# A change to a kernel

A Trainium2 kernel in Tile for eight cores. Each change is traced through the code before it is run; then its result is given, and at the end why.

## The inputs

From the reference program:

~~~python
kernel_name = 'mk_seq_preln_d1_jaxref_r8_0c5eb3'
~~~

The reference program's inputs, by name, type and shape, before any split over the cores:

~~~text
L0_attn_x: bfloat16 [32, 256, 128]
L0_attn_Wq: bfloat16 [128, 128]
L0_attn_Wk: bfloat16 [128, 128]
L0_attn_Wv: bfloat16 [128, 128]
L0_attn_Wo: bfloat16 [128, 128]
L0_ffn_gate_kernel: bfloat16 [128, 16]
L0_ffn_gate_bias: bfloat16 [16]
L0_ffn_w_gate: bfloat16 [16, 128, 64]
L0_ffn_w_up: bfloat16 [16, 128, 64]
L0_ffn_w_down: bfloat16 [16, 64, 128]
L0_ffn_sw_gate: bfloat16 [128, 128]
L0_ffn_sw_up: bfloat16 [128, 128]
L0_ffn_sw_down: bfloat16 [128, 128]
~~~

## The kernel

This version passes the check below.

~~~python
import ml_dtypes
import numpy as np
import concourse.bass as bass
import concourse.tile as tile
from concourse import mybir
from concourse.libnrt import PhysicalAddress, get_dma_mask_from_physical, logical_to_physical_core_id
from concourse.kernels.custom_comms.operand import DstId, remote_transfer
BF = mybir.dt.bfloat16
FH = mybir.dt.float16
F32 = mybir.dt.float32
ALU = mybir.AluOpType
ACTF = mybir.ActivationFunctionType
AX = mybir.AxisListType
DVE_HEADS = 5
ENG = mybir.EngineType
CORES = ("core_a", "core_b", "hbm")
def input_shard_spec():
    return {"L0_attn_x": (CORES, None, None)}
def _tables():
    ident = np.eye(128, dtype=np.float32)
    p = np.arange(128)[:, None] % 64
    up = (np.arange(128)[:, None] >= 64)
    i = np.arange(64)[None, :]
    own = (i >= p).astype(np.float32)
    nxt = (p > i).astype(np.float32)
    m0 = np.concatenate([np.where(up, nxt, own), np.where(up, own, nxt)], 1)
    m1 = np.concatenate([np.where(up, 0.0, own), np.where(up, own, nxt)], 1)
    heads = (((np.arange(128)[:, None] // 8) % 4) == np.arange(4)[None, :]).astype(np.float32)
    tie = np.broadcast_to(np.arange(16) * -1.2e-7, (128, 16)).astype(np.float32)
    return (np.concatenate([ident, m0, m1], 1).astype(ml_dtypes.bfloat16), ident.astype(np.float16),
            np.concatenate([heads, tie], 1).astype(np.float32))
def kernel(tc, ins, outs):
    nc = tc.nc
    out = outs[0]
    x = ins["L0_attn_x"]
    tb_b, tb_h, tb_f = _tables()
    table_b = nc.inline_tensor(tb_b, "table_b")
    table_h = nc.inline_tensor(tb_h, "table_h")
    table_f = nc.inline_tensor(tb_f, "table_f")
    comb_dram = nc.dram_tensor("comb_dram", [2, 16, 512], BF)
    from contextlib import ExitStack
    with ExitStack() as es:
        const = es.enter_context(tc.sbuf_pool(name="const", bufs=1))
        work = es.enter_context(tc.sbuf_pool(name="work", bufs=2))
        big = es.enter_context(tc.psum_pool(name="big", bufs=2))
        acc = es.enter_context(tc.psum_pool(name="acc", bufs=2))
        tr = es.enter_context(tc.psum_pool(name="tr", bufs=2))
        nc.scalar.preload_act_table_set("natural_log_exp_and_others")
        xs = const.tile([128, 8, 128], BF, name="xs")
        xv = x[:, :, :].rearrange("b (p k) c -> p b k c", k=2)
        xb = xs[:].rearrange("p (b k) c -> p b k c", k=2)
        wn = const.tile([128, 4, 128], BF, name="wn")
        cb_t = const.tile([128, 384], BF, name="cb_t")
        idh = const.tile([128, 128], FH, name="idh")
        cf = const.tile([128, 20], F32, name="cf")
        W = {nm: ins["L0_attn_W" + nm][:, :] for nm in "qkvo"}
        nc.sync.dma_start(out=xb[:, 0], in_=xv[:, 0])
        nc.scalar.dma_start(out=cb_t[:], in_=table_b[:, :])
        nc.gpsimd.dma_start(out=idh[:], in_=table_h[:, :])
        nc.sync.dma_start(out=wn[:, 0, :], in_=W["q"])
        nc.scalar.dma_start(out=wn[:, 1, :], in_=W["k"])
        nc.gpsimd.dma_start(out=xb[:, 2], in_=xv[:, 2])
        nc.sync.dma_start(out=xb[:, 1], in_=xv[:, 1])
        nc.scalar.dma_start(out=wn[:, 2, :], in_=W["v"])
        nc.gpsimd.dma_start(out=xb[:, 3], in_=xv[:, 3])
        nc.sync.dma_start(out=cf[:], in_=table_f[:, :])
        nc.sync.dma_start(out=wn[:, 3, :], in_=W["o"])
        gk = const.tile([128, 16], BF, name="gk")
        nc.sync.dma_start(out=gk[:], in_=ins["L0_ffn_gate_kernel"][:, :])
        gb = const.tile([128, 16], BF, name="gb")
        nc.sync.dma_start(out=gb[:], in_=ins["L0_ffn_gate_bias"][:].partition_broadcast(128))
        wg = const.tile([128, 9, 128], BF, name="wg")
        wu = const.tile([128, 9, 128], BF, name="wu")
        wd = const.tile([128, 9, 128], BF, name="wd")
        for w, a, bnm in ((wg, "w_gate", "sw_gate"), (wu, "w_up", "sw_up")):
            nc.sync.dma_start(out=w[:, 0:8, :].rearrange("p a (e m) -> p (a e) m", e=2),
                              in_=ins["L0_ffn_" + a][:, :, :].rearrange("e h m -> h e m"))
            nc.sync.dma_start(out=w[:, 8, :], in_=ins["L0_ffn_" + bnm][:, :])
        nc.sync.dma_start(out=wd[:, 0:8, :], in_=ins["L0_ffn_w_down"][:, :, :].flatten_outer_dims().rearrange("(a p) h -> p a h", p=128))
        nc.sync.dma_start(out=wd[:, 8, :], in_=ins["L0_ffn_sw_down"][:, :])
        idb = cb_t[:, 0:128]
        msk = cb_t[:, 128:384].rearrange("p (k f) -> p k f", k=2)
        vz = const.tile([128, 4, 2, 16, 9], FH, name="vz")
        vf = const.tile([128, 8, 16, 9], FH, name="vf")
        zero = const.tile([128, 512], BF, name="zero")
        bias = const.tile([128, 16], F32, name="bias")
        kc = const.tile([128, 4], F32, name="kc")
        nc.vector.memset(kc[:, 0:2], 1e-5)
        nc.vector.memset(kc[:, 2:4], -0.5)
        nc.vector.memset(vf[:, :, :, 8], 1.0)
        nc.vector.memset(zero[:], 0.0)
        nc.gpsimd.memset(vz[0:64, :, 1], 0.0)
        nc.gpsimd.memset(vz[64:128, :, 0], 0.0)
        xn = const.tile([128, 8, 128], FH, name="xn")
        xnT = const.tile([128, 1024], FH, name="xnT")
        kT = const.tile([128, 1024], FH, name="kT")
        qT = const.tile([128, 1024], FH, name="qT")
        qm = const.tile([128, 4, 1024], FH, name="qm")
        wt = const.tile([128, 4, 128], BF, name="wt")
        x1 = const.tile([128, 8, 128], F32, name="x1")
        xn2T = const.tile([128, 8, 128], FH, name="xn2T")
        lg = const.tile([128, 8, 16], F32, name="lg")
        mine = const.tile([128, 8, 128], BF, name="mine")
        every = [const.tile([128, 8, 512], BF, name="every%d" % k) for k in range(2)]
        scale = float(1.0 / np.sqrt(8.0))
        st_, mv_, rs_ = {}, {}, {}
        def ln_stats(key, src):
            st = work.tile([128, 2, 6], F32, name="st", bufs=3)
            mv = work.tile([128, 2, 2], F32, name="mv", bufs=3)
            for k in range(2):
                nc.vector.bn_stats(out=st[:, k, :], in_=src[:, k, :])
                nc.vector.bn_aggr(out=mv[:, k, :], in_=st[:, k, :])
            mv_[key] = mv
        def ln_rstd(key, pool=False):
            rs = work.tile([128, 2], F32, name="rs", bufs=3)
            mv = mv_[key]
            if pool:
                nc.gpsimd.tensor_tensor(out=rs[:], in0=mv[:, :, 1], in1=kc[:, 0:2], op=ALU.add)
                nc.gpsimd.tensor_tensor(out=rs[:], in0=rs[:], in1=kc[:, 2:4], op=ALU.pow)
            else:
                nc.scalar.activation(out=rs[:], in_=mv[:, :, 1], func=ACTF.Ln, bias=kc[:, 0:1])
                nc.scalar.activation(out=rs[:], in_=rs[:], func=ACTF.Exp, scale=-0.5)
            rs_[key] = rs
        def ln_apply(key, src, dst, eng):
            for k in range(2):
                eng.tensor_scalar(out=dst[:, k, :], in0=src[:, k, :], scalar1=mv_[key][:, k, 0:1], scalar2=rs_[key][:, k:k + 1],
                                  op0=ALU.subtract, op1=ALU.mult)
        def xsb(b):
            return xs[:, 2 * b:2 * b + 2, :]
        def prep0(b):
            ln_stats(("a", b), xsb(b))
        def prep1(b):
            ln_rstd(("a", b))
            ln_apply(("a", b), xsb(b), xn[:, 2 * b:2 * b + 2, :], nc.vector)
        def prep2(b):
            sl = slice(256 * b, 256 * b + 256)
            xp = tr.tile([128, 2, 128], FH, name="xp", tag="tr")
            for k in range(2):
                nc.tensor.transpose(xp[:, k, :], xn[:, 2 * b + k, :], idh[:])
            nc.vector.tensor_copy(out=xnT[:, sl].rearrange("c (p k) -> c p k", k=2), in_=xp[:].rearrange("c k p -> c p k"))
        def prep3(b):
            sl = slice(256 * b, 256 * b + 256)
            qk = acc.tile([128, 2, 256], F32, name="qk", tag="acc")
            for k in range(2):
                nc.tensor.matmul(qk[:, k, :], lhsT=wt[:, k, :], rhs=xnT[:, sl], start=True, stop=True)
            nc.scalar.copy(out=qT[:, sl], in_=qk[:, 0, :])
            if b < 1:
                nc.vector.tensor_copy(out=kT[:, sl], in_=qk[:, 1, :])
            else:
                nc.scalar.copy(out=kT[:, sl], in_=qk[:, 1, :])
            for j in range(4):
                eng = nc.vector
                eng.tensor_scalar(out=qm[:, j, sl], in0=qT[:, sl], scalar1=cf[:, j:j + 1], scalar2=None, op0=ALU.mult)
        def prep4(b):
            vp = tr.tile([128, 2, 16, 8], F32, name="vp", tag="tr")
            for k in range(2):
                t = 2 * b + k
                nc.tensor.matmul(vp[:, k].rearrange("p h d -> p (h d)"), lhsT=xnT[:, 128 * t:128 * t + 128], rhs=wt[:, 2, :], start=True, stop=True)
            nc.scalar.copy(out=vf[:, 2 * b:2 * b + 2, :, 0:8].rearrange("p t h d -> p (t h) d"), in_=vp[:].rearrange("p t h d -> p (t h) d"))
            nc.gpsimd.tensor_copy(out=vz[0:64, b, 0], in_=vf[0:64, 2 * b])
            nc.gpsimd.tensor_copy(out=vz[64:128, b, 1], in_=vf[64:128, 2 * b])
        o_, pt_, s_ = {}, {}, {}
        def score(u):
            t, rr = u // 2, u % 2
            hf = t % 2
            s = big.tile([128, 2, 4, 128], F32, name="s", tag="big")
            s_[u] = s
            for r2 in range(2):
                r = 2 * rr + r2
                rows = slice(32 * r, 32 * r + 32)
                nc.tensor.matmul(s[0:64, r2, :, :], lhsT=kT[rows, 128 * t:128 * t + 64],
                                 rhs=qm[rows, :, 128 * t:128 * t + 128], start=True, stop=True, tile_position=(32 * r, 0))
                lo = 128 * t + (128 if hf == 0 else 64)
                base = qm[rows, :, lo:lo + 64]
                rhs = bass.AP(base.tensor, base.offset, [base.ap[0], base.ap[1], [-64 if hf == 0 else 0, 2], base.ap[2]])
                nc.tensor.matmul(s[64:128, r2, :, :].rearrange("p j (k i) -> p j k i", k=2), lhsT=kT[rows, 128 * t + 64:128 * t + 128],
                                 rhs=rhs, start=True, stop=True, tile_position=(32 * r, 64))
        def prob(u):
            hf = (u // 2) % 2
            pt = work.tile([128, 8, 128], BF, name="pt", bufs=4)
            pt_[u] = pt
            nc.scalar.activation(out=pt[:], in_=s_[u][:].rearrange("p r j c -> p (r j) c"), func=ACTF.Exp, scale=scale)
            mk = msk[:, hf, :].unsqueeze(1)
            for eng, a, n in ((nc.vector, 0, DVE_HEADS), (nc.gpsimd, DVE_HEADS, 8 - DVE_HEADS)):
                if n:
                    eng.tensor_tensor(out=pt[:, a:a + n, :], in0=pt[:, a:a + n, :], in1=mk.to_broadcast([128, n, 128]), op=ALU.mult)
        def values(u):
            t, rr = u // 2, u % 2
            b, hf = t // 2, t % 2
            if u % 4 == 0:
                o = acc.tile([128, 2, 16, 9], F32, name="o", tag="acc")
                o_[b] = o
                nc.tensor.matmul(o[:].rearrange("p t h d -> p (t h d)"), lhsT=zero[:, 0:128], rhs=zero[:, 0:288], start=True, stop=False, skip_group_check=True)
            o, pt = o_[b], pt_[u]
            for k in range(8):
                h = 8 * rr + k
                if hf == 0:
                    nc.tensor.matmul(o[0:64, :, h, :], lhsT=pt[:, k, 0:64], rhs=vz[:, b, :, h, :], start=False, stop=False, skip_group_check=True)
                    nc.tensor.matmul(o[64:128, 0, h, :], lhsT=pt[:, k, 64:128], rhs=vf[:, t, h, :], start=False, stop=True, skip_group_check=True)
                else:
                    nc.tensor.matmul(o[:, 1, h, :], lhsT=pt[:, k, :], rhs=vf[:, t, h, :], start=False, stop=True, skip_group_check=True)
        hold = {}
        def post0(b):
            o = o_[b]
            rl = work.tile([128, 2, 16], F32, name="rl")
            nc.vector.reciprocal(out=rl[:], in_=o[:, :, :, 8])
            on = work.tile([128, 2, 16, 8], FH, name="on")
            nc.vector.tensor_tensor(out=on[:].rearrange("p t h d -> p (t h) d"), in0=o[:, :, :, 0:8].rearrange("p t h d -> p (t h) d"),
                                    in1=rl[:].rearrange("p t h -> p (t h)").unsqueeze(2).to_broadcast([128, 32, 8]), op=ALU.mult)
            hold["on", b] = on
        def post1(b):
            on = hold["on", b]
            op = tr.tile([128, 2, 128], FH, name="op", tag="tr")
            for k in range(2):
                nc.tensor.transpose(op[:, k, :], on[:, k].rearrange("p h d -> p (h d)"), idh[:])
            oT = work.tile([128, 2, 128], FH, name="oT")
            nc.scalar.copy(out=oT[:], in_=op[:])
            hold["oT", b] = oT
        def post2(b):
            ap = tr.tile([128, 2, 128], F32, name="ap", tag="tr")
            od = hold["oT", b][:].rearrange("c t p -> c (t p)").rearrange("c (p k) -> c k p", k=2)
            for k in range(2):
                nc.tensor.matmul(ap[:, k, :], lhsT=od[:, k, :], rhs=wt[:, 3, :], start=True, stop=True)
            xb1 = x1[:, 2 * b:2 * b + 2, :]
            nc.vector.tensor_tensor(out=xb1, in0=ap[:], in1=xsb(b), op=ALU.add)
            ln_stats(("f", b), xb1)
        def post3(b):
            ln_rstd(("f", b), pool=(b == 3))
            xn2 = work.tile([128, 2, 128], FH, name="xn2")
            ln_apply(("f", b), x1[:, 2 * b:2 * b + 2, :], xn2, nc.vector)
            hold["xn2", b] = xn2
        def post4(b):
            xn2 = hold["xn2", b]
            xp2 = tr.tile([128, 2, 128], FH, name="xp2", tag="tr")
            for k in range(2):
                nc.tensor.transpose(xp2[:, k, :], xn2[:, k, :], idh[:])
            nc.vector.tensor_copy(out=xn2T[:, 2 * b:2 * b + 2, :], in_=xp2[:])
        def post5(b):
            lp = tr.tile([128, 2, 16], F32, name="lp", tag="tr")
            for k in range(2):
                nc.tensor.matmul(lp[:, k, :], lhsT=xn2T[:, 2 * b + k, :], rhs=gk[:], start=True, stop=True)
            lb = lg[:, 2 * b:2 * b + 2, :]
            if b == 3:
                nc.scalar.activation(out=lb, in_=lp[:], func=ACTF.Tanh, scale=0.5)
                nc.vector.tensor_scalar(out=lb, in0=lb, scalar1=0.5, scalar2=0.5, op0=ALU.mult, op1=ALU.add)
            else:
                nc.scalar.activation(out=lb, in_=lp[:], func=ACTF.Exp, scale=-1.0)
                nc.vector.tensor_scalar(out=lb, in0=lb, scalar1=1.0, scalar2=None, op0=ALU.add)
                nc.vector.reciprocal(out=lb, in_=lb)
        cbs = {}
        def router(hb):
            T = 4
            e = lg[:, 4 * hb:4 * hb + 4, :]
            sc = work.tile([128, T, 16], F32, name="sc")
            nc.vector.tensor_tensor(out=sc[:], in0=e, in1=bias[:].unsqueeze(1).to_broadcast([128, T, 16]), op=ALU.add)
            s2 = sc[:].rearrange("p t (g k) -> p (t g) k", k=2)
            hi = work.tile([128, T * 8], F32, name="hi")
            ps = work.tile([128, T * 8], F32, name="ps")
            nc.vector.tensor_tensor(out=hi[:], in0=s2[:, :, 0], in1=s2[:, :, 1], op=ALU.max)
            nc.vector.tensor_tensor(out=ps[:], in0=s2[:, :, 0], in1=s2[:, :, 1], op=ALU.add)
            h2 = hi[:].rearrange("p (g k) -> p g k", k=2)
            p2 = ps[:].rearrange("p (g k) -> p g k", k=2)
            gs = work.tile([128, T * 4], F32, name="gs")
            nc.vector.tensor_tensor(out=gs[:], in0=h2[:, :, 0], in1=h2[:, :, 1], op=ALU.add)
            nc.vector.tensor_tensor(out=gs[:], in0=gs[:], in1=p2[:, :, 0], op=ALU.max)
            nc.vector.tensor_tensor(out=gs[:], in0=gs[:], in1=p2[:, :, 1], op=ALU.max)
            g2 = gs[:].rearrange("p (g k) -> p g k", k=2)
            gh = work.tile([128, T * 2], F32, name="gh")
            gl = work.tile([128, T * 2], F32, name="gl")
            nc.vector.tensor_tensor(out=gh[:], in0=g2[:, :, 0], in1=g2[:, :, 1], op=ALU.max)
            nc.vector.tensor_tensor(out=gl[:], in0=g2[:, :, 0], in1=g2[:, :, 1], op=ALU.min)
            gh2 = gh[:].rearrange("p (g k) -> p g k", k=2)
            gl2 = gl[:].rearrange("p (g k) -> p g k", k=2)
            ta = work.tile([128, T], F32, name="ta")
            tb = work.tile([128, T], F32, name="tb")
            nc.vector.tensor_tensor(out=ta[:], in0=gh2[:, :, 0], in1=gh2[:, :, 1], op=ALU.min)
            nc.vector.tensor_tensor(out=tb[:], in0=gl2[:, :, 0], in1=gl2[:, :, 1], op=ALU.max)
            nc.vector.tensor_tensor(out=ta[:], in0=ta[:], in1=tb[:], op=ALU.max)
            gm = work.tile([128, T, 4], F32, name="gm")
            nc.vector.tensor_tensor(out=gm[:], in0=gs[:].rearrange("p (t g) -> p t g", g=4),
                                    in1=ta[:].unsqueeze(2).to_broadcast([128, T, 4]), op=ALU.is_ge)
            mk = work.tile([128, T, 16], F32, name="mk")
            nc.vector.tensor_tensor(out=mk[:].rearrange("p t (g k) -> p (t g) k", k=4), in0=sc[:].rearrange("p t (g k) -> p (t g) k", k=4),
                                    in1=gm[:].rearrange("p t g -> p (t g)").unsqueeze(2).to_broadcast([128, T * 4, 4]), op=ALU.mult)
            t8 = work.tile([128, T, 8], F32, name="t8")
            for t in range(T):
                nc.vector.max(out=t8[:, t, :], in_=mk[:, t, :])
            sm = work.tile([128, T], F32, name="sm")
            nc.vector.tensor_reduce(out=sm[:], in_=t8[:, :, 0:4], axis=AX.X, op=ALU.add)
            nc.vector.tensor_scalar(out=sm[:], in0=sm[:], scalar1=1e-20, scalar2=None, op0=ALU.add)
            nc.vector.reciprocal(out=sm[:], in_=sm[:])
            ge = work.tile([128, T, 16], F32, name="ge")
            nc.vector.tensor_tensor(out=ge[:], in0=mk[:], in1=t8[:, :, 3:4].to_broadcast([128, T, 16]), op=ALU.is_ge)
            nc.vector.scalar_tensor_tensor(out=ge[:], in0=ge[:], scalar=2.5, in1=mk[:], op0=ALU.mult, op1=ALU.mult)
            cw = work.tile([128, 16, T], BF, name="cw")
            nc.vector.tensor_tensor(out=cw[:].rearrange("p e t -> p t e"), in0=ge[:], in1=sm[:].unsqueeze(2).to_broadcast([128, T, 16]), op=ALU.mult)
            cp = tr.tile([64, 128], BF, name="cp", tag="tr")
            nc.tensor.transpose(cp[:], cw[:].rearrange("p e t -> p (e t)"), idb)
            cT = work.tile([64, 128], BF, name="cT")
            nc.vector.tensor_copy(out=cT[:], in_=cp[:])
            nc.sync.dma_start(out=comb_dram[hb].rearrange("e (t p) -> (e t) p", p=128), in_=cT[:])
            cb = const.tile([128, 8, 512], BF, name="cb%d" % hb)
            v = comb_dram[hb].rearrange("(a e) n -> e a n", e=2)
            for s in range(2):
                nc.sync.dma_start(out=cb[64 * s:64 * s + 64, :, :], in_=v[s].unsqueeze(0).to_broadcast([64, 8, 512]))
            cbs[hb] = cb
        gu_, hh_, y_ = {}, {}, {}
        def gate_up(hb, a):
            rhs = xn2T[:, 4 * hb:4 * hb + 4, :].rearrange("p t c -> p (t c)")
            gu = big.tile([128, 2, 512], F32, name="gu", tag="big")
            nc.tensor.matmul(gu[:, 0, :], lhsT=wg[:, a, :], rhs=rhs, start=True, stop=True)
            nc.tensor.matmul(gu[:, 1, :], lhsT=wu[:, a, :], rhs=rhs, start=True, stop=True)
            gu_[hb, a] = gu
        def hidden(hb, a):
            gu = gu_[hb, a]
            sg = work.tile([128, 512], BF, name="sg", bufs=3)
            nc.scalar.activation(out=sg[:], in_=gu[:, 0, :], func=ACTF.Silu)
            hh = work.tile([128, 512], BF, name="hh", bufs=10)
            if a in (1, 3, 5):
                ub = work.tile([128, 512], BF, name="ub")
                nc.scalar.copy(out=ub[:], in_=gu[:, 1, :])
                nc.vector.tensor_tensor(out=hh[:], in0=ub[:], in1=sg[:], op=ALU.mult)
            else:
                nc.vector.tensor_tensor(out=hh[:], in0=gu[:, 1, :], in1=sg[:], op=ALU.mult)
            hh_[hb, a] = hh
        def combine(hb, a):
            hh = hh_[hb, a]
            if a < 8:
                eng = nc.gpsimd if a in (0, 2, 4) else nc.vector
                eng.tensor_tensor(out=hh[:], in0=hh[:], in1=cbs[hb][:, a, :], op=ALU.mult)
        def down(hb, a, first, last):
            if first:
                y = acc.tile([128, 4, 128], F32, name="y", tag="acc")
                y_[hb] = y
                nc.tensor.matmul(y[:].rearrange("p t c -> p (t c)"), lhsT=zero[:, 0:128], rhs=zero[:], start=True, stop=False, skip_group_check=True)
            y, hh = y_[hb], hh_[hb, a]
            for t in range(4):
                nc.tensor.matmul(y[:, t, :], lhsT=hh[:, 128 * t:128 * t + 128], rhs=wd[:, a, :], start=False, stop=last, skip_group_check=True)
            if last:
                nc.vector.tensor_tensor(out=mine[:, 4 * hb:4 * hb + 4, :], in0=y[:], in1=x1[:, 4 * hb:4 * hb + 4, :], op=ALU.add)
        cc = es.enter_context(tc.collective(replica_groups=[list(range(8))], shared_outs=[every[0][:], every[1][:]], sems=2))
        ov = out[:, :, :].rearrange("(r h b) (p k) c -> h p r b (k c)", r=8, h=2, k=2)
        def send(hb):
            src = mine[:, 4 * hb:4 * hb + 4, :]
            flat = src.rearrange("p t c -> p (t c)")
            for arm in tc.SwitchCoreId([ENG.Pool, ENG.SP]):
                rank = arm.logical % 8
                root = logical_to_physical_core_id(arm.logical - rank, arm.node_id_4, trn_type="TRN2")
                if rank:
                    pa = PhysicalAddress.from_phys(root)
                    cc.remote_dma_fused([remote_transfer(dst_ids=[DstId(rid=pa.rid, pnc=pa.pnc)],
                                                         dma_engine_mask=get_dma_mask_from_physical(arm.pa.phys, root),
                                                         remote_sem=cc.sems[hb].sem, src=flat, dst=every[hb][:, rank, :])])
                else:
                    cc.wait_entry_barrier(synchronizes=[])
                    inc = 0
                    for r in range(1, 8):
                        peer = logical_to_physical_core_id(arm.logical + r, arm.node_id_4, trn_type="TRN2")
                        inc += bin(get_dma_mask_from_physical(peer, arm.pa.phys)).count("1")
                    nc.sync.dma_start(out=ov[hb, :, 0], in_=src.rearrange("p (b k) c -> p b (k c)", k=2))
                    cc.wait_inc(cc.sems[hb], inc, acquire=[every[hb][:]])
                    for r in range(1, 8):
                        nc.sync.dma_start(out=ov[hb, :, r], in_=every[hb][:, r, :].rearrange("p (b f) -> p b f", b=2))
        with tc.manual_schedule(engines={ENG.PE, ENG.Activation}):
            wtp = tr.tile([128, 4, 128], BF, name="wtp", tag="tr")
            for k in range(3):
                nc.tensor.transpose(wtp[:, k, :], wn[:, k, :], idb)
            prep0(0)
            prep1(0)
            nc.scalar.copy(out=wt[:, 0:3, :], in_=wtp[:, 0:3, :])
            prep2(0)
            prep3(0)
            prep0(1)
            prep1(1)
            score(0)
            prep2(1)
            prep4(0)
            prob(0)
            score(1)
            prep3(1)
            prob(1)
            prep4(1)
            nc.tensor.transpose(wtp[:, 3, :], wn[:, 3, :], idb)
            nc.scalar.copy(out=wt[:, 3, :], in_=wtp[:, 3, :])
            nc.gpsimd.tensor_add(out=bias[:], in0=cf[:, 4:20], in1=gb[:])
            preps = [prep0, prep1, prep2, prep3, prep4]
            posts = [post0, post1, post2, post3, post4, post5]
            work_at = {}
            for b in (2, 3):
                for k, f in enumerate(preps):
                    work_at.setdefault(4 * (b - 2) + k - (k == 4), []).append((f, b))
            for b in range(4):
                for k, f in enumerate(posts):
                    work_at.setdefault(4 * b + 4 + k, []).append((f, b))
            order = (8, 1, 3, 5, 0, 2, 4, 6, 7)
            moe = [(hb, a) for hb in range(2) for a in order]
            LAG = 5
            gi = [0]
            def gate_next():
                if gi[0] < len(moe):
                    gate_up(*moe[gi[0]])
                    gi[0] += 1
            for u in range(16):
                if u > 1:
                    prob(u)
                if u + 2 < 16:
                    score(u + 2)
                else:
                    gate_next()
                if u > 0:
                    values(u - 1)
                for f, b in work_at.get(u, []):
                    f(b)
                if u == 14:
                    router(0)
            for i in range(len(moe) + LAG):
                if i == 0:
                    values(15)
                if i < len(moe):
                    hidden(*moe[i])
                    gate_next()
                for f, b in work_at.get(16 + i, []):
                    f(b)
                if i == 5:
                    router(1)
                if i >= LAG:
                    hb, a = moe[i - LAG]
                    combine(hb, a)
                    down(hb, a, a == order[0], a == order[-1])
                    if a == order[-1]:
                        send(hb)
~~~

## The check

Each version is built for the chip and then run in the instruction-level simulator with its race detector on. The run must end, and the outputs must be finite and agree with the reference within bounds. A version can fail by a data race, a semaphore race, a deadlock, NaN or inf, wrong values, a read of memory that it has not written, or a refusal by the build. The simulator fills memory that was never written with NaN and refuses most reads of bytes that still belong to an earlier tile. Tile gives a tile its slot at its first write; tiles of one tag take their slots in the order in which the code first writes them, while other ready work may be reordered; a deadlock over slots is found when the kernel is built. The race detector takes semaphore waits and drains, with what follows from them, as order. Queue order serves between TensorE's matmuls and transposes, except in the row-tile case below; on another engine it does not order a compute instruction's write after an earlier compute instruction's read, whatever the distance. It also counts as data races, when nothing orders them, two engines on one PSUM bank and 32-partition quadrant, reads included; two matmuls from different row tiles of one tiling mode into one bank and quadrant; and two Pool instructions in which different Q7 cores both read or both write the same 16 partitions, the cores being counted from each operand's start partition. A wait on an engine's compute instruction covers its earlier compute instructions. Most reads of SBUF or PSUM bytes last written under another tensor's name are refused, padding included.

## Change 1, to the kernel above

~~~diff
--- before.py
+++ after.py
@@ -127,38 +127,45 @@
                                   op0=ALU.subtract, op1=ALU.mult)
         def xsb(b):
             return xs[:, 2 * b:2 * b + 2, :]
-        def prep0(b):
+        hold = {}
+        def p_stats(b):
             ln_stats(("a", b), xsb(b))
-        def prep1(b):
+        def p_rstd(b):
             ln_rstd(("a", b))
+        def p_apply(b):
             ln_apply(("a", b), xsb(b), xn[:, 2 * b:2 * b + 2, :], nc.vector)
-        def prep2(b):
+        def p_tr(b):
+            xp = tr.tile([128, 2, 128], FH, name="xp", tag="tr")
+            for k in range(2):
+                nc.tensor.transpose(xp[:, k, :], xn[:, 2 * b + k, :], idh[:])
+            hold["xp", b] = xp
+        def p_xnT(b):
             sl = slice(256 * b, 256 * b + 256)
-            xp = tr.tile([128, 2, 128], FH, name="xp", tag="tr")
-            for k in range(2):
-                nc.tensor.transpose(xp[:, k, :], xn[:, 2 * b + k, :], idh[:])
-            nc.vector.tensor_copy(out=xnT[:, sl].rearrange("c (p k) -> c p k", k=2), in_=xp[:].rearrange("c k p -> c p k"))
-        def prep3(b):
+            nc.vector.tensor_copy(out=xnT[:, sl].rearrange("c (p k) -> c p k", k=2), in_=hold["xp", b][:].rearrange("c k p -> c p k"))
+        def p_qk(b):
             sl = slice(256 * b, 256 * b + 256)
             qk = acc.tile([128, 2, 256], F32, name="qk", tag="acc")
             for k in range(2):
                 nc.tensor.matmul(qk[:, k, :], lhsT=wt[:, k, :], rhs=xnT[:, sl], start=True, stop=True)
-            nc.scalar.copy(out=qT[:, sl], in_=qk[:, 0, :])
-            if b < 1:
-                nc.vector.tensor_copy(out=kT[:, sl], in_=qk[:, 1, :])
-            else:
-                nc.scalar.copy(out=kT[:, sl], in_=qk[:, 1, :])
-            for j in range(4):
-                eng = nc.vector
-                eng.tensor_scalar(out=qm[:, j, sl], in0=qT[:, sl], scalar1=cf[:, j:j + 1], scalar2=None, op0=ALU.mult)
-        def prep4(b):
+            hold["qk", b] = qk
+        def p_v(b):
             vp = tr.tile([128, 2, 16, 8], F32, name="vp", tag="tr")
             for k in range(2):
                 t = 2 * b + k
                 nc.tensor.matmul(vp[:, k].rearrange("p h d -> p (h d)"), lhsT=xnT[:, 128 * t:128 * t + 128], rhs=wt[:, 2, :], start=True, stop=True)
-            nc.scalar.copy(out=vf[:, 2 * b:2 * b + 2, :, 0:8].rearrange("p t h d -> p (t h) d"), in_=vp[:].rearrange("p t h d -> p (t h) d"))
+            hold["vp", b] = vp
+        def p_qT(b):
+            nc.scalar.copy(out=qT[:, 256 * b:256 * b + 256], in_=hold["qk", b][:, 0, :])
+        def p_kT(b, eng):
+            eng(out=kT[:, 256 * b:256 * b + 256], in_=hold["qk", b][:, 1, :])
+        def p_vf(b):
+            nc.scalar.copy(out=vf[:, 2 * b:2 * b + 2, :, 0:8].rearrange("p t h d -> p (t h) d"), in_=hold["vp", b][:].rearrange("p t h d -> p (t h) d"))
             nc.gpsimd.tensor_copy(out=vz[0:64, b, 0], in_=vf[0:64, 2 * b])
             nc.gpsimd.tensor_copy(out=vz[64:128, b, 1], in_=vf[64:128, 2 * b])
+        def p_qm(b):
+            sl = slice(256 * b, 256 * b + 256)
+            for j in range(4):
+                nc.vector.tensor_scalar(out=qm[:, j, sl], in0=qT[:, sl], scalar1=cf[:, j:j + 1], scalar2=None, op0=ALU.mult)
         o_, pt_, s_ = {}, {}, {}
         def score(u):
             t, rr = u // 2, u % 2
@@ -175,12 +182,13 @@
                 rhs = bass.AP(base.tensor, base.offset, [base.ap[0], base.ap[1], [-64 if hf == 0 else 0, 2], base.ap[2]])
                 nc.tensor.matmul(s[64:128, r2, :, :].rearrange("p j (k i) -> p j k i", k=2), lhsT=kT[rows, 128 * t + 64:128 * t + 128],
                                  rhs=rhs, start=True, stop=True, tile_position=(32 * r, 64))
-        def prob(u):
-            hf = (u // 2) % 2
+        def expo(u):
             pt = work.tile([128, 8, 128], BF, name="pt", bufs=4)
             pt_[u] = pt
             nc.scalar.activation(out=pt[:], in_=s_[u][:].rearrange("p r j c -> p (r j) c"), func=ACTF.Exp, scale=scale)
-            mk = msk[:, hf, :].unsqueeze(1)
+        def mask(u):
+            pt = pt_[u]
+            mk = msk[:, (u // 2) % 2, :].unsqueeze(1)
             for eng, a, n in ((nc.vector, 0, DVE_HEADS), (nc.gpsimd, DVE_HEADS, 8 - DVE_HEADS)):
                 if n:
                     eng.tensor_tensor(out=pt[:, a:a + n, :], in0=pt[:, a:a + n, :], in1=mk.to_broadcast([128, n, 128]), op=ALU.mult)
@@ -199,8 +207,7 @@
                     nc.tensor.matmul(o[64:128, 0, h, :], lhsT=pt[:, k, 64:128], rhs=vf[:, t, h, :], start=False, stop=True, skip_group_check=True)
                 else:
                     nc.tensor.matmul(o[:, 1, h, :], lhsT=pt[:, k, :], rhs=vf[:, t, h, :], start=False, stop=True, skip_group_check=True)
-        hold = {}
-        def post0(b):
+        def f_norm(b):
             o = o_[b]
             rl = work.tile([128, 2, 16], F32, name="rl")
             nc.vector.reciprocal(out=rl[:], in_=o[:, :, :, 8])
@@ -208,43 +215,55 @@
             nc.vector.tensor_tensor(out=on[:].rearrange("p t h d -> p (t h) d"), in0=o[:, :, :, 0:8].rearrange("p t h d -> p (t h) d"),
                                     in1=rl[:].rearrange("p t h -> p (t h)").unsqueeze(2).to_broadcast([128, 32, 8]), op=ALU.mult)
             hold["on", b] = on
-        def post1(b):
+        def f_otr(b):
             on = hold["on", b]
             op = tr.tile([128, 2, 128], FH, name="op", tag="tr")
             for k in range(2):
                 nc.tensor.transpose(op[:, k, :], on[:, k].rearrange("p h d -> p (h d)"), idh[:])
+            hold["op", b] = op
+        def f_oT(b):
             oT = work.tile([128, 2, 128], FH, name="oT")
-            nc.scalar.copy(out=oT[:], in_=op[:])
+            nc.scalar.copy(out=oT[:], in_=hold["op", b][:])
             hold["oT", b] = oT
-        def post2(b):
+        def f_wo(b):
             ap = tr.tile([128, 2, 128], F32, name="ap", tag="tr")
             od = hold["oT", b][:].rearrange("c t p -> c (t p)").rearrange("c (p k) -> c k p", k=2)
             for k in range(2):
                 nc.tensor.matmul(ap[:, k, :], lhsT=od[:, k, :], rhs=wt[:, 3, :], start=True, stop=True)
+            hold["ap", b] = ap
+        def f_x1(b):
             xb1 = x1[:, 2 * b:2 * b + 2, :]
-            nc.vector.tensor_tensor(out=xb1, in0=ap[:], in1=xsb(b), op=ALU.add)
+            nc.vector.tensor_tensor(out=xb1, in0=hold["ap", b][:], in1=xsb(b), op=ALU.add)
             ln_stats(("f", b), xb1)
-        def post3(b):
-            ln_rstd(("f", b), pool=(b == 3))
+        def f_rstd(b):
+            ln_rstd(("f", b), pool=(b >= 2))
+        def f_apply(b):
             xn2 = work.tile([128, 2, 128], FH, name="xn2")
             ln_apply(("f", b), x1[:, 2 * b:2 * b + 2, :], xn2, nc.vector)
             hold["xn2", b] = xn2
-        def post4(b):
-            xn2 = hold["xn2", b]
+        def f_tr(b):
             xp2 = tr.tile([128, 2, 128], FH, name="xp2", tag="tr")
             for k in range(2):
-                nc.tensor.transpose(xp2[:, k, :], xn2[:, k, :], idh[:])
-            nc.vector.tensor_copy(out=xn2T[:, 2 * b:2 * b + 2, :], in_=xp2[:])
-        def post5(b):
+                nc.tensor.transpose(xp2[:, k, :], hold["xn2", b][:, k, :], idh[:])
+            hold["xp2", b] = xp2
+        def f_xT(b):
+            nc.vector.tensor_copy(out=xn2T[:, 2 * b:2 * b + 2, :], in_=hold["xp2", b][:])
+        def f_lg(b):
             lp = tr.tile([128, 2, 16], F32, name="lp", tag="tr")
             for k in range(2):
                 nc.tensor.matmul(lp[:, k, :], lhsT=xn2T[:, 2 * b + k, :], rhs=gk[:], start=True, stop=True)
+            hold["lp", b] = lp
+        def f_sig(b):
             lb = lg[:, 2 * b:2 * b + 2, :]
-            if b == 3:
-                nc.scalar.activation(out=lb, in_=lp[:], func=ACTF.Tanh, scale=0.5)
+            if b >= 2:
+                nc.scalar.activation(out=lb, in_=hold["lp", b][:], func=ACTF.Tanh, scale=0.5)
+            else:
+                nc.scalar.activation(out=lb, in_=hold["lp", b][:], func=ACTF.Exp, scale=-1.0)
+        def f_sg2(b):
+            lb = lg[:, 2 * b:2 * b + 2, :]
+            if b >= 2:
                 nc.vector.tensor_scalar(out=lb, in0=lb, scalar1=0.5, scalar2=0.5, op0=ALU.mult, op1=ALU.add)
             else:
-                nc.scalar.activation(out=lb, in_=lp[:], func=ACTF.Exp, scale=-1.0)
                 nc.vector.tensor_scalar(out=lb, in0=lb, scalar1=1.0, scalar2=None, op0=ALU.add)
                 nc.vector.reciprocal(out=lb, in_=lb)
         cbs = {}
@@ -253,51 +272,72 @@
             e = lg[:, 4 * hb:4 * hb + 4, :]
             sc = work.tile([128, T, 16], F32, name="sc")
             nc.vector.tensor_tensor(out=sc[:], in0=e, in1=bias[:].unsqueeze(1).to_broadcast([128, T, 16]), op=ALU.add)
+            yield
             s2 = sc[:].rearrange("p t (g k) -> p (t g) k", k=2)
             hi = work.tile([128, T * 8], F32, name="hi")
             ps = work.tile([128, T * 8], F32, name="ps")
             nc.vector.tensor_tensor(out=hi[:], in0=s2[:, :, 0], in1=s2[:, :, 1], op=ALU.max)
+            yield
             nc.vector.tensor_tensor(out=ps[:], in0=s2[:, :, 0], in1=s2[:, :, 1], op=ALU.add)
+            yield
             h2 = hi[:].rearrange("p (g k) -> p g k", k=2)
             p2 = ps[:].rearrange("p (g k) -> p g k", k=2)
             gs = work.tile([128, T * 4], F32, name="gs")
             nc.vector.tensor_tensor(out=gs[:], in0=h2[:, :, 0], in1=h2[:, :, 1], op=ALU.add)
+            yield
             nc.vector.tensor_tensor(out=gs[:], in0=gs[:], in1=p2[:, :, 0], op=ALU.max)
+            yield
             nc.vector.tensor_tensor(out=gs[:], in0=gs[:], in1=p2[:, :, 1], op=ALU.max)
+            yield
             g2 = gs[:].rearrange("p (g k) -> p g k", k=2)
             gh = work.tile([128, T * 2], F32, name="gh")
             gl = work.tile([128, T * 2], F32, name="gl")
             nc.vector.tensor_tensor(out=gh[:], in0=g2[:, :, 0], in1=g2[:, :, 1], op=ALU.max)
+            yield
             nc.vector.tensor_tensor(out=gl[:], in0=g2[:, :, 0], in1=g2[:, :, 1], op=ALU.min)
+            yield
             gh2 = gh[:].rearrange("p (g k) -> p g k", k=2)
             gl2 = gl[:].rearrange("p (g k) -> p g k", k=2)
             ta = work.tile([128, T], F32, name="ta")
             tb = work.tile([128, T], F32, name="tb")
             nc.vector.tensor_tensor(out=ta[:], in0=gh2[:, :, 0], in1=gh2[:, :, 1], op=ALU.min)
+            yield
             nc.vector.tensor_tensor(out=tb[:], in0=gl2[:, :, 0], in1=gl2[:, :, 1], op=ALU.max)
+            yield
             nc.vector.tensor_tensor(out=ta[:], in0=ta[:], in1=tb[:], op=ALU.max)
+            yield
             gm = work.tile([128, T, 4], F32, name="gm")
             nc.vector.tensor_tensor(out=gm[:], in0=gs[:].rearrange("p (t g) -> p t g", g=4),
                                     in1=ta[:].unsqueeze(2).to_broadcast([128, T, 4]), op=ALU.is_ge)
+            yield
             mk = work.tile([128, T, 16], F32, name="mk")
             nc.vector.tensor_tensor(out=mk[:].rearrange("p t (g k) -> p (t g) k", k=4), in0=sc[:].rearrange("p t (g k) -> p (t g) k", k=4),
                                     in1=gm[:].rearrange("p t g -> p (t g)").unsqueeze(2).to_broadcast([128, T * 4, 4]), op=ALU.mult)
+            yield
             t8 = work.tile([128, T, 8], F32, name="t8")
             for t in range(T):
                 nc.vector.max(out=t8[:, t, :], in_=mk[:, t, :])
+            yield
             sm = work.tile([128, T], F32, name="sm")
             nc.vector.tensor_reduce(out=sm[:], in_=t8[:, :, 0:4], axis=AX.X, op=ALU.add)
+            yield
             nc.vector.tensor_scalar(out=sm[:], in0=sm[:], scalar1=1e-20, scalar2=None, op0=ALU.add)
+            yield
             nc.vector.reciprocal(out=sm[:], in_=sm[:])
+            yield
             ge = work.tile([128, T, 16], F32, name="ge")
             nc.vector.tensor_tensor(out=ge[:], in0=mk[:], in1=t8[:, :, 3:4].to_broadcast([128, T, 16]), op=ALU.is_ge)
+            yield
             nc.vector.scalar_tensor_tensor(out=ge[:], in0=ge[:], scalar=2.5, in1=mk[:], op0=ALU.mult, op1=ALU.mult)
+            yield
             cw = work.tile([128, 16, T], BF, name="cw")
             nc.vector.tensor_tensor(out=cw[:].rearrange("p e t -> p t e"), in0=ge[:], in1=sm[:].unsqueeze(2).to_broadcast([128, T, 16]), op=ALU.mult)
+            yield
             cp = tr.tile([64, 128], BF, name="cp", tag="tr")
             nc.tensor.transpose(cp[:], cw[:].rearrange("p e t -> p (e t)"), idb)
             cT = work.tile([64, 128], BF, name="cT")
             nc.vector.tensor_copy(out=cT[:], in_=cp[:])
+            yield
             nc.sync.dma_start(out=comb_dram[hb].rearrange("e (t p) -> (e t) p", p=128), in_=cT[:])
             cb = const.tile([128, 8, 512], BF, name="cb%d" % hb)
             v = comb_dram[hb].rearrange("(a e) n -> e a n", e=2)
@@ -361,68 +401,118 @@
                     cc.wait_inc(cc.sems[hb], inc, acquire=[every[hb][:]])
                     for r in range(1, 8):
                         nc.sync.dma_start(out=ov[hb, :, r], in_=every[hb][:, r, :].rearrange("p (b f) -> p b f", b=2))
-        with tc.manual_schedule(engines={ENG.PE, ENG.Activation}):
+        with tc.manual_schedule(engines={ENG.PE, ENG.Activation, ENG.DVE}):
             wtp = tr.tile([128, 4, 128], BF, name="wtp", tag="tr")
             for k in range(3):
                 nc.tensor.transpose(wtp[:, k, :], wn[:, k, :], idb)
-            prep0(0)
-            prep1(0)
+            p_stats(0)
+            p_rstd(0)
             nc.scalar.copy(out=wt[:, 0:3, :], in_=wtp[:, 0:3, :])
-            prep2(0)
-            prep3(0)
-            prep0(1)
-            prep1(1)
+            p_apply(0)
+            p_tr(0)
+            p_xnT(0)
+            p_qk(0)
+            p_stats(1)
+            p_rstd(1)
+            p_qT(0)
+            p_kT(0, nc.vector.tensor_copy)
+            p_qm(0)
             score(0)
-            prep2(1)
-            prep4(0)
-            prob(0)
             score(1)
-            prep3(1)
-            prob(1)
-            prep4(1)
+            expo(0)
+            p_v(0)
+            p_apply(1)
+            p_tr(1)
+            p_xnT(1)
+            p_qk(1)
+            p_vf(0)
+            p_qT(1)
+            p_kT(1, nc.scalar.copy)
+            mask(0)
+            p_qm(1)
+            p_v(1)
+            expo(1)
             nc.tensor.transpose(wtp[:, 3, :], wn[:, 3, :], idb)
+            p_vf(1)
             nc.scalar.copy(out=wt[:, 3, :], in_=wtp[:, 3, :])
+            mask(1)
             nc.gpsimd.tensor_add(out=bias[:], in0=cf[:, 4:20], in1=gb[:])
-            preps = [prep0, prep1, prep2, prep3, prep4]
-            posts = [post0, post1, post2, post3, post4, post5]
-            work_at = {}
+            act, dve, pe = {}, {}, {}
+            def at(d, step, f, *a):
+                d.setdefault(step, []).append((f, a))
             for b in (2, 3):
-                for k, f in enumerate(preps):
-                    work_at.setdefault(4 * (b - 2) + k - (k == 4), []).append((f, b))
+                z = 4 * (b - 2)
+                at(dve, z, p_stats, b)
+                at(act, z + 1, p_rstd, b)
+                at(dve, z + 2, p_apply, b)
+                at(pe, z + 2, p_tr, b)
+                at(dve, z + 3, p_xnT, b)
+                at(pe, z + 3, p_qk, b)
+                at(pe, z + 3, p_v, b)
+                at(act, z + 4, p_qT, b)
+                at(act, z + 4, p_kT, b, nc.scalar.copy)
+                at(act, z + 4, p_vf, b)
+                at(dve, z + 5, p_qm, b)
             for b in range(4):
-                for k, f in enumerate(posts):
-                    work_at.setdefault(4 * b + 4 + k, []).append((f, b))
+                z = 4 * b
+                at(dve, z + 5, f_norm, b)
+                at(pe, z + 5, f_otr, b)
+                at(act, z + 6, f_oT, b)
+                at(pe, z + 6, f_wo, b)
+                at(dve, z + 7, f_x1, b)
+                at(act, z + 8, f_rstd, b)
+                at(dve, z + 9, f_apply, b)
+                at(pe, z + 9, f_tr, b)
+                at(dve, z + 10, f_xT, b)
+                at(pe, z + 10, f_lg, b)
+                at(act, z + 11, f_sig, b)
+                at(dve, z + 12, f_sg2, b)
+            def run(d, step):
+                for f, a in d.get(step, []):
+                    f(*a)
             order = (8, 1, 3, 5, 0, 2, 4, 6, 7)
             moe = [(hb, a) for hb in range(2) for a in order]
             LAG = 5
             gi = [0]
+            chains = []
+            def drain(n):
+                for _ in range(n):
+                    if chains:
+                        try:
+                            next(chains[0])
+                        except StopIteration:
+                            chains.pop(0)
             def gate_next():
                 if gi[0] < len(moe):
                     gate_up(*moe[gi[0]])
                     gi[0] += 1
             for u in range(16):
                 if u > 1:
-                    prob(u)
+                    expo(u)
                 if u + 2 < 16:
                     score(u + 2)
                 else:
                     gate_next()
+                run(act, u)
+                run(dve, u)
+                if u > 1:
+                    mask(u)
                 if u > 0:
                     values(u - 1)
-                for f, b in work_at.get(u, []):
-                    f(b)
-                if u == 14:
-                    router(0)
+                run(pe, u)
             for i in range(len(moe) + LAG):
+                u = 16 + i
                 if i == 0:
                     values(15)
                 if i < len(moe):
                     hidden(*moe[i])
                     gate_next()
-                for f, b in work_at.get(16 + i, []):
-                    f(b)
-                if i == 5:
-                    router(1)
+                run(act, u)
+                run(dve, u)
+                if i in (0, 8):
+                    chains.append(router(i // 8))
+                drain(9)
+                run(pe, u)
                 if i >= LAG:
                     hb, a = moe[i - LAG]
                     combine(hb, a)
~~~

### Trace

1. The diff in order.
- The prep functions are split into p_stats, p_rstd, p_apply, p_tr, p_xnT, p_qk, p_v, p_qT, p_kT, p_vf and p_qm. They touch tags tr and acc, and buffers xn, xnT, qT, kT, qm, vf and vz.
- prob becomes expo and mask (pt).
- The posts become f_norm through f_sg2 (tags tr and work, buffers x1, xn2T, lg).
- The Pool rstd and the Tanh form now cover b >= 2.
- router becomes a generator with yields, driven by drain(9).
- manual_schedule gains ENG.DVE.
- The prologue is reordered, with p_v(0) ahead of p_tr(1).
- work_at becomes the tables act, dve and pe. Each u step now runs expo, score or gate_next, act, dve, mask, values, pe.
- router(0) moves to i=0 and router(1) to i=8.

2. Prologue slots of tag tr (two slots). wtp holds one until `nc.scalar.copy(out=wt[:, 3, :]...`. xp0 takes the other and p_xnT(0) frees it. vp0 then takes it in p_v(0), and the code writes p_tr(1) before p_vf(0), which frees vp0. Is that a cycle? PE stops at p_tr(1). ACT before p_vf(0) holds p_rstd(1), p_qT(0) and expo(0). expo(0) needs score(0), which PE has already issued and which rests on p_qm(0) from DVE. Nothing in that set needs PE work after p_tr(1), so ACT reaches the vf copy and the slot comes free. xp1 is freed by p_xnT(1), which precedes mask(0) and p_qm(1) on DVE, so vp1 follows.

3. Prologue data. mask(0) needs expo(0). p_qm(1) needs p_qT(1), written earlier. p_vf(1) follows p_v(1). The last wtp transpose writes a region of a tile that is still live. The order of first use is sound.

4. Slots of tag acc. The order of first writes is qk0, qk1, o0 (u=1), qk2 (u=3), o1 (u=5), qk3 (u=7), o2 (u=9), o3 (u=13), y0 (i=5), y1 (i=14). For o1, qk2 is read at act step 4, and o0 is released by f_norm(0) at dve step 5, ahead of values(4). o3 is read at step 17, y0 comes at step 21. No cycle appears.

5. Slots of tag tr in the loop.
- u=9 puts f_tr(0) and f_otr(1) on PE. Their readers f_xT(0) and f_oT(1) run at u=10, before f_lg(0) and f_wo(1).
- u=17 puts f_tr(2) and f_otr(3). At u=18 both are read before the drain allocates cp, and cT's copy frees cp before f_lg(2) and f_wo(3) need both slots.
- The pattern repeats without more than two live tiles.

6. Tag big. score(u+2) follows expo(u), so s(u) has its reader in front. At u=14, gu for moe[0] follows expo(14), and u=15 is alike. At i, hidden(i) reads its gu before gate_next allocates. hh has 10 slots with a lag of 5. mv and rs have 3 slots, and their keys retire in time.

7. The router generator. It has 21 yields, so the 22nd next ends it. With drain(9), i=0 makes 9 calls, i=1 makes 18, and i=2 reaches the end, setting cbs[0]. The first use of cbs[0] is combine(0,1) at i=6. router(1) starts at i=8 and ends at i=10; cbs[1] is first used at i=15. router(0) reads lg of b=1, written by f_sg2(1) at step 16, and run(dve, 16) precedes the append. f_sg2(3) is at 24, which is i=8, also first. These close.

8. Attention data in the loop. score(8) at u=6 needs qm of b=2, written at dve step 5. score(12) at u=10 needs b=3, written at step 9. values(8) at u=9 needs vf of b=2, copied at act step 4. f_norm(3) at 17 follows values(15) at i=0.

9. Data of gate_up. It reads `xn2T[:, 4 * hb:4 * hb + 4, :]`, four tiles from two values of b. For hb=1, the sequence gives moe[0] at u=14, moe[1] at u=15 and moe[i+2] at step i, so moe[9] = (1, 8) comes at i=7, step 23. f_xT(3) is at 12+10 = 22, one step before. That half holds.

10. The same question for hb=0: is xn2T[:, 2:4, :] written before moe[0] at u=14? Its writer is f_xT(1), placed by `at(dve, z + 10, f_xT, b)` with z=4, hence step 14. At u=14 the condition `u + 2 < 16` is false, so `gate_next()` runs and calls gate_up(0, 8). Only afterwards come `run(act, u)` and `run(dve, u)`, where f_xT(1) sits. In the old code post4(1) was at 4+4+4 = 12, two steps earlier.

11. Is there any other writer of those bytes? xn2T is a const tile with one buffer. f_xT(0) at step 10 fills only [:, 0:2, :], so the tile has its slot, yet columns 2 and 3 are bare. Dependencies follow the order of the code, so the matmul is given no read-after-write edge to a later copy. Instead f_xT(1) gets a write-after-read edge and waits for both gate_up matmuls. PE order is manual too. The read therefore always finds unwritten bytes, on every schedule.

12. Consequence. `nc.tensor.matmul(gu[:, 0, :], lhsT=wg[:, a, :], rhs=rhs...` streams 512 columns, and columns 256 to 511 are the simulator's NaN fill. It would go on through Silu into hh and y[:, 2:4] of hb=0. The second gate_up at u=15 comes after f_xT(1) and is clean.

13. Remaining operands. The Pool tensor_tensor calls of f_rstd read SBUF mv, rs and kc only, so no PSUM reaches Pool. All of these are legal. Swapping Exp for Tanh at b=2 computes the same sigmoid.

14. Weighing. No slot cycle was found, and the build has no evident reason to refuse. The certain fault is the first gate_up at u=14, reading half of its moving operand before f_xT(1) writes it. It should be met as a read of never-written memory. The same event could be reported as NaN, which is the second candidate.

Verdict before the run: it reads memory that it has not written, or goes out of bounds (chance of passing: 3 in 100).

### Result

The version read memory that it had not written, or went out of bounds.

~~~text
concourse.bass_interp.WorkerFailure: Worker process crashed during simulation: 1 (exit code 1), 2 (exit code 1), 3 (exit code 1), 4 (exit code 1), 5 (exit code 1), 6 (exit code 1), 7 (exit code 1), 8 (exit code 1)
Worker 1 raised RuntimeError: Attempt to read data for sbuf tensor xn2T_157 (id: 28) accessed memory that's partially uninitialized
(The other workers' errors are in this exception's `raised`, and on stderr.)
~~~

## Trying a fix

Steps 10 and 11 of the trace found this fault: the message's `xn2T_157` is `xn2T`, and "partially uninitialized" matches tiles 2 and 3, unwritten at `gate_up(0, 8)`. That call must follow `run(dve, 14)`; advancing `f_xT(1)` would crowd `f_tr(1)` at PE step 13.

~~~diff
--- before.py
+++ after.py
@@ -492,8 +492,8 @@
                 if u + 2 < 16:
                     score(u + 2)
-                else:
-                    gate_next()
                 run(act, u)
                 run(dve, u)
+                if u + 2 >= 16:
+                    gate_next()
                 if u > 1:
                     mask(u)
~~~

At u=14 `f_xT(1)` now precedes the matmul, and its transposes stand at PE step 13, so no cycle arises. The order of tiles in tag big is unchanged, with `expo(14)` ahead of the first `gu`. For hb=1, `f_xT(3)` at step 22 precedes step 23. The remaining risk is a fault hidden so far: the new DVE order, two slots of tag tr, or routing under Tanh for b=2. Chance of passing: 87 in 100.

The patched version passed the check.

The run confirms the order in the simulator; the patched version was not run on a chip. The patch cures the fault: `gate_up(0, 8)` now waits for `f_xT(1)`, an order its data needs. All stages of the change stay. The call at u=15 moves too, though it needed no repair, and the order on PE is unchanged. Starting the gate calls at u=15 would be another place, not tried.

## Why change 1 failed

The deciding rule comes from the Tile model and the code: dependencies follow code order, so a write placed later gives the read no edge to wait on. Before the change, `post4(1)` at step 12 stood ahead of the first `gate_next()`. On a chip the matmul would take whatever bytes SBUF held, giving wrong values for that block (not run).

The trace in hindsight. Steps 10 and 11 decided it, and they hold. Recounts agree: 21 yields in router, moe[9] at i=7 (step 23) after f_xT(3) at step 22. The result settles step 14's doubt between an unwritten read and NaN: the read is refused first. That the version reached the simulator bears out that the slot orders for tr, acc and big build. No step rested on left-out lines.

To carry over. When work is split into stages on a new step table, compare the step of each read with the steps of the writes that must fill the bytes it reads, and where both fall in one step, check their order inside the loop body. This holds whether or not the engine's schedule is manual, because the dependencies follow the order of the code. A write to other parts of the same tile may come later, as `f_xT(3)` does after `gate_up(0, 8)`.
